# A change to a kernel

A Trainium2 kernel in Tile. Each change is traced through the code before it is run; then its result is given, and at the end why.

## The inputs

From the reference program:

~~~python
kernel_name = 'mk_flamingo_gated_d2_seqx_r4_0fbf85'
~~~

The reference program's inputs, by name, type and shape:

~~~text
x: float32 [4, 512, 256]
ctx_1024: float32 [4, 512, 256]
g_xattn: float32 [2]
g_ffn: float32 [2]
L0_xattn_Wq: float32 [256, 256]
L0_xattn_bq: float32 [256]
L0_xattn_Wk: float32 [256, 256]
L0_xattn_bk: float32 [256]
L0_xattn_Wv: float32 [256, 256]
L0_xattn_bv: float32 [256]
L0_xattn_Wo: float32 [256, 256]
L0_xattn_bo: float32 [256]
L0_ffn_W1: float32 [1024, 256]
L0_ffn_b1: float32 [1024]
L0_ffn_W2: float32 [256, 1024]
L0_ffn_b2: float32 [256]
L1_xattn_Wq: float32 [256, 256]
L1_xattn_Wk: float32 [256, 256]
L1_xattn_Wv: float32 [256, 256]
L1_ffn_W_router: float32 [256, 4]
L1_ffn_W1: float32 [4, 256, 1024]
L1_ffn_b1: float32 [4, 1024]
L1_ffn_Wo: float32 [1024, 256]
L1_ffn_bo: float32 [256]
L1_ffn_ln_gamma: float32 [256]
L1_ffn_ln_beta: float32 [256]
~~~

## The kernel

This version passes the check below. Parts that the changes do not touch are left out, as marked.

~~~python
from contextlib import ExitStack
import numpy as np
import concourse.bass as bass
import concourse.tile as tile
from concourse import mybir
from concourse.bass import ts
from concourse.masks import make_identity
from concourse._compat import with_exitstack
F32 = mybir.dt.float32
U32 = mybir.dt.uint32
AF = mybir.ActivationFunctionType
ALU = mybir.AluOpType
AX = mybir.AxisListType
PSUM = bass.MemoryType.PSUM
ET = mybir.EngineType
P = 128
B, S, D = 4, 512, 256
H, DK = 16, 16
NT = S // P
NC = D // P
HG = 4
HP = 32
VW = DK + 1
FF, NF = 1024, 8
NE = 4
SCALE = 1.0 / np.sqrt(DK)
DECAY = 0.1
TT = B * NT
T_FULL = 9
T_ALL = TT + NE - 1
LEAD = 6
SLOT = 3.1
SPARE = (DK, 0)
@with_exitstack
def flamingo_kernel(ctx: ExitStack, tc: tile.TileContext, t: dict, out: bass.AP):
# ... lines 36 to 39 left out
    const = ctx.enter_context(tc.tile_pool(name="const", bufs=1))
    wts = ctx.enter_context(tc.tile_pool(name="wts", bufs=2))
    dram = ctx.enter_context(tc.tile_pool(name="dram", bufs=1, space=bass.MemoryType.DRAM))
    sml = ctx.enter_context(tc.tile_pool(name="sml", bufs=4))
    ps = ctx.enter_context(tc.tile_pool(name="ps", bufs=8, space=PSUM))
    def bank_psum(name):
        return ps.tile([P, 512], F32, tag="bank", name=name)
    x = [const.tile([P, NT, D], F32, tag=f"x{b}", name=f"x{b}") for b in range(B)]
    cT = [const.tile([P, NC, S], F32, tag=f"cT{b}", name=f"cT{b}") for b in range(B)]
    def load_x(b):
        nc.sync.dma_start(out=x[b], in_=t["x"][b].rearrange("(n p) d -> p n d", p=P))
    def load_c(b, eng):
        eng.dma_start(out=cT[b], in_=t["ctxT"][b].rearrange("(c p) s -> p c s", p=P))
    def load_attn(layer):
        got = {}
        for src in ("wk", "wv", "wq"):
            w = const.tile([P, NC, D], F32, tag=src, name=f"{src}{layer}")
            nc.sync.dma_start(out=w, in_=t[f"{src}{layer}"].rearrange("(c p) f -> p c f", p=P))
            got[src] = w
        return got
    qkb = const.tile([P, 2, NC], F32, tag="qkb", name="qkb")
    nc.scalar.dma_start(out=qkb, in_=t["qkb"].rearrange("r p t -> p r t"))
    half = const.tile([P, 2], F32, tag="half", name="half")
    nc.scalar.dma_start(out=half, in_=t["half"])
    ext = const.tile([P, 2, 2, NT], F32, tag="ext", name="ext")
    nc.scalar.dma_start(out=ext, in_=t["ext"])
    load_x(0)
    load_c(0, nc.scalar)
    attn_w = [load_attn(0)]
    gates = const.tile([P, 4], F32, tag="gates", name="gates")
    nc.sync.dma_start(out=gates, in_=t["gates"].partition_broadcast(P))
    rows = const.tile([P, 6, D], F32, tag="rows", name="rows")
    nc.sync.dma_start(out=rows, in_=t["rows"].partition_broadcast(P))
    bv0, bo0, b20, bo1, gam1, bet1 = (rows[:, i, :] for i in range(6))
    load_x(1)
    load_c(1, nc.sync)
    wo0 = const.tile([P, NC, D], F32, tag="wo0", name="wo0")
    nc.sync.dma_start(out=wo0, in_=t["wo0"].rearrange("(c p) f -> p c f", p=P))
    b10 = const.tile([P, NF], F32, tag="b10", name="b10")
    nc.sync.dma_start(out=b10, in_=t["b10"])
    def weight_place(name):
        return wts.tile([P, NC * FF + NF], F32, tag="wff", name=name)
    w1f, w2f = (weight_place(name)[:, 0 : NC * FF] for name in ("w1q", "w2q"))
    w1q = w1f.rearrange("p (c f) -> p c f", c=NC)
    w2q = w2f.rearrange("p (c f) -> p c f", c=NF)
    nc.sync.dma_start(out=w1q, in_=t["w10"].rearrange("(c p) f -> p c f", p=P))
    nc.sync.dma_start(out=w2q, in_=t["w20"].rearrange("(c p) f -> p c f", p=P))
    for b in range(2, B):
        load_x(b)
        load_c(b, nc.sync)
    wr = const.tile([P, NC, NE], F32, tag="wr", name="wr")
    nc.sync.dma_start(out=wr, in_=t["wr"].rearrange("(c p) e -> p c e", p=P))
    ident = const.tile([P, P], F32, tag="ident", name="ident")
    make_identity(nc, ident)
    power = const.tile([P, NT], F32, tag="power", name="power")
    nc.gpsimd.memset(power, -0.5)
    warm = const.tile([P, 1], F32, tag="warm", name="warm")
    nc.scalar.activation(warm, power[:, 0:1], AF.Exp)
    att = tc.tile_pool(name="att", bufs=2)
    act = att.__enter__()
    kpos = act.tile([P, S], F32, tag="q2", name="kpos")
    nc.gpsimd.iota(
        kpos, pattern=[[1, S]], base=0, channel_multiplier=0, allow_small_or_imprecise_dtypes=True
    )
    bqk = const.tile([P, 2, NC, 2], F32, tag="bqk", name="bqk")
    for i in range(2):
        for e in range(2):
            nc.vector.tensor_scalar_mul(bqk[:, i, :, e], qkb[:, i, :], half[:, e : e + 1])
    kext = [[], []]
    def key_rows(tt, eng):
        for e in range(2):
            kx = wts.tile([P, S], F32, tag="xg", name=f"kx{tt}{e}", bufs=4)
            beta = sml.tile([P, NT], F32, tag="beta", name=f"beta{tt}{e}")
            eng.tensor_scalar(beta, ext[:, e, 1, :], bqk[:, 1, tt, e : e + 1], None, ALU.add)
            for kt in range(NT):
                eng.tensor_scalar(
                    kx[:, ts(kt, P)], kpos[:, ts(kt, P)], ext[:, e, 0, kt : kt + 1],
                    beta[:, kt : kt + 1], ALU.mult, ALU.add,
                )
            kext[tt].append(kx)
    key_rows(0, nc.vector)
    tok = sml.tile([P, NT], F32, tag="tokpos", name="tokpos", bufs=1)
    nc.gpsimd.iota(
        tok, pattern=[[-P, NT]], base=0, channel_multiplier=-1, allow_small_or_imprecise_dtypes=True
    )
    m_sb = [[], []]
    def maxima_places(layer):
        for e in range(2):
            m = act.tile([P, NT, HG, HP], F32, tag=f"m{layer}{e}", name=f"m{layer}{e}", bufs=1)
            nc.gpsimd.memset(m, 0.0)
            if layer == 0:
                for n in range(NT):
                    r = SPARE[e] + 1 + n
                    nc.gpsimd.memset(m[:, n, :, r : r + 1], -1.0)
                    nc.gpsimd.tensor_copy(
                        m[:, n, :, r + NT : r + NT + 1],
                        tok[:, n : n + 1].unsqueeze(1).to_broadcast([P, HG, 1]),
                    )
            m_sb[layer].append(m)
    def counting(shape, pattern, base, up, name):
        c = const.tile([P, *shape], F32, tag=name, name=name)
        nc.gpsimd.iota(
            c, pattern=pattern, base=base, channel_multiplier=up,
            allow_small_or_imprecise_dtypes=True,
        )
        return c
    dec = const.tile([P, P], F32, tag="dec", name="dec")
    tg = const.tile([P, 4], F32, tag="tg", name="tg")
    gx0, gx1, gf0, gf1 = (tg[:, i : i + 1] for i in range(4))
    def decay():
        nc.gpsimd.iota(
            dec, pattern=[[1, P]], base=0, channel_multiplier=-1,
            allow_small_or_imprecise_dtypes=True,
        )
        nc.scalar.activation(tg, gates, AF.Tanh)
        nc.scalar.activation(dec, dec, AF.Abs)
        nc.scalar.activation(dec, dec, AF.Exp, scale=-DECAY)
    VC = H * VW + HP - VW
    v_sb = []
    def value_places():
        for i in range(2):
            v = act.tile([P, NT, VC + 1], F32, tag=f"v{i}", name=f"v{i}", bufs=1)
            nc.gpsimd.memset(v, 0.0)
            vh = v[:, :, 0 : H * VW].rearrange("p n (h w) -> p n h w", w=VW)
            for n in range(NT):
                nc.gpsimd.memset(vh[:, n, :, DK : DK + 1], 1.0)
            v_sb.append((v, vh))
    kone = const.tile([P, 2], F32, tag="kone", name="kone")
    ones = const.tile([P, P], F32, tag="ones", name="ones")
    before = const.tile([P, P], F32, tag="before", name="before")
    order = const.tile([P, NT, NE], F32, tag="order", name="order")
    made = {}
    count = const.tile([P, TT + 1, NE], F32, tag="count", name="count")
    def other_constants():
        nc.gpsimd.memset(kone, 1.0)
        nc.gpsimd.tensor_tensor(kone, kone, half, ALU.subtract)
        nc.gpsimd.memset(ones, 1.0)
        nc.gpsimd.memset(before, 1.0)
        nc.gpsimd.affine_select(
            before, before, pattern=[[1, P]], base=-1, channel_multiplier=-1,
            compare_op=ALU.is_ge, fill=0.0,
        )
        for e in range(NE):
            nc.gpsimd.memset(order[:, :, e : e + 1], float(NE - e))
        made["from_one"] = counting([P], [[1, P]], 1, 0, "from_one")
        made["tiles_of"] = counting([TT], [[P, TT]], 0, 0, "tiles_of")
        made["token"] = counting([TT], [[P, TT]], 1, 1, "token")
        made["part"] = counting([1], [[0, 1]], 0, 1, "part")
        nc.gpsimd.memset(count[:, 0, :], 0.0)
        for row, g in ((bo0, gx0), (b20, gf0), (gam1, gf1), (bet1, gf1)):
            nc.vector.tensor_scalar_mul(row, row, g)
    def quantize(flat, name):
        thr = sml.tile([P, 2], F32, tag="qthr", name=f"qthr_{name}")
        part = sml.tile([P, 4], F32, tag="qpart", name=f"qpart_{name}")
        def total(i):
            return lambda: nc.vector.tensor_reduce(
                part[:, i : i + 1], flat[:, ts(i, 512)], AX.X, ALU.add, apply_absolute_value=True
            )
        def limits():
            nc.vector.tensor_reduce(part[:, 0:1], part, AX.X, ALU.add)
            tot = bank_psum(f"qtot_{name}")
            nc.tensor.matmul(tot[:, 0:1], lhsT=ones, rhs=part[:, 0:1], start=True, stop=True)
            mean = sml.tile([P, 1], F32, tag="qmean", name=f"qmean_{name}")
            nc.vector.tensor_scalar(mean, tot[:, 0:1], 1.0 / (D * FF), 1e-5, ALU.mult, ALU.add)
            nc.vector.tensor_scalar(thr[:, 0:1], mean, 0.5, None, ALU.mult)
            nc.vector.tensor_scalar(thr[:, 1:2], mean, -0.5, None, ALU.mult)
        negs = {}
        def under(i):
            def run():
                negs[i] = wts.tile([P, 512], F32, tag="h", name=f"neg_{name}{i}", bufs=8)
                nc.gpsimd.tensor_scalar(negs[i], flat[:, ts(i, 512)], thr[:, 1:2], None, ALU.is_lt)
            return run
        def over(i):
            def run():
                w = flat[:, ts(i, 512)]
                nc.vector.scalar_tensor_tensor(w, w, thr[:, 0:1], negs[i], ALU.is_gt, ALU.subtract)
            return run
        return [
            *((total(i), 0, int(i > 0)) for i in range(4)), (limits, 0.2, 1),
            *((f(i), 0, 1) for i in range(4) for f in (under, over)),
        ]
    def moments(src, eps, name):
        k = src.shape[1]
        mv = sml.tile([P, NT, 2], F32, tag="mv", name=f"mv_{name}")[:, 0:k, :]
        for n in range(k):
            st = sml.tile([P, 6], F32, tag="st", name=f"st_{name}{n}")
            nc.vector.bn_stats(st, src[:, n, :])
            nc.vector.bn_aggr(mv[:, n, :], st)
        var = sml.tile([P, NT], F32, tag="var", name=f"var_{name}")[:, 0:k]
        nc.gpsimd.tensor_scalar(var, mv[:, :, 1], eps, None, ALU.add)
        rstd = sml.tile([P, NT], F32, tag="rstd", name=f"rstd_{name}")[:, 0:k]
        nc.gpsimd.tensor_tensor(rstd, var, power[:, 0:k], ALU.pow)
        fix = sml.tile([P, NT], F32, tag="fix", name=f"fix_{name}")[:, 0:k]
        nc.gpsimd.tensor_tensor(fix, rstd, rstd, ALU.mult)
        nc.gpsimd.tensor_tensor(fix, fix, var, ALU.mult)
        nc.gpsimd.tensor_scalar(fix, fix, -0.5, 1.5, ALU.mult, ALU.add)
        nc.gpsimd.tensor_tensor(rstd, rstd, fix, ALU.mult)
        return mv, rstd
    def layernorm(src, dst, eps, name, eng=None):
        mv, rstd = moments(src, eps, name)
        for n in range(NT):
            (eng or nc.gpsimd).tensor_scalar(
                dst[:, n, :], src[:, n, :], mv[:, n, 0:1], rstd[:, n : n + 1], ALU.subtract, ALU.mult
            )
    def transposed(src, dst, name):
        for c in range(NC):
            pt = bank_psum(f"pt_{name}{c}")
            for n in range(NT):
                nc.tensor.transpose(pt[:, ts(n, P)], src[:, n, ts(c, P)], ident)
            (nc.scalar.copy if c == 0 else nc.vector.tensor_copy)(dst[:, c, :], pt)
    def residual(b, n0, operand, chunks, w, g, name):
        py = bank_psum(f"py_{name}{n0}").rearrange("p (j d) -> p j d", d=D)
        for n in range(2):
            for c in range(chunks):
                nc.tensor.matmul(
                    py[:, n, :], lhsT=operand(c, n0 + n), rhs=w[:, c, :],
                    start=(c == 0), stop=(c == chunks - 1),
                )
        xs = x[b][:, n0 : n0 + 2, :]
        nc.vector.scalar_tensor_tensor(xs, py, g, xs, ALU.mult, ALU.add)
    groups = [(layer, b, g // 2, g % 2) for layer in range(2) for b in range(B) for g in range(4)]
    xTs, qs, ks, q2s, pos, os_ = {}, {}, {}, {}, {}, {}
    ps_exp = {}
    def prepare(layer, b, eng=None):
        nm = f"a{layer}_{b}"
        st = {}
        def norm():
            st["xn"] = act.tile([P, NT, D], F32, tag="xn", name=f"xn_{nm}")
            layernorm(x[b], st["xn"], 1e-5, nm, eng)
        def turn():
            xTs[layer, b] = act.tile([P, NC, S], F32, tag="xT", name=f"xT_{nm}", bufs=3)
            transposed(st["xn"], xTs[layer, b], nm)
        def values(n0):
            def run():
                wv = attn_w[layer]["wv"]
                vh = v_sb[b % 2][1]
                pv = bank_psum(f"pv{nm}{n0}")
                for n in range(2):
                    for c in range(NC):
                        nc.tensor.matmul(
                            pv[:, ts(n, D)], lhsT=cT[b][:, c, ts(n0 + n, P)], rhs=wv[:, c, :],
                            start=(c == 0), stop=(c == NC - 1),
                        )
                for n in range(2):
                    to = vh[:, n0 + n, :, 0:DK]
                    of = pv[:, ts(n, D)].rearrange("p (h d) -> p h d", d=DK)
                    if layer == 0:
                        nc.vector.tensor_tensor(
                            to, of, bv0.rearrange("p (h d) -> p h d", d=DK), ALU.add
                        )
                    elif n == 0:
                        nc.scalar.activation(to, of, AF.Relu)
                    else:
                        nc.vector.tensor_scalar(to, of, 0.0, None, ALU.max)
            return run
        return [(norm, 0, 0), (turn, 0.9, 2)], [(values(0), 1.75, 0), (values(2), 1.75, 0)]
    def project(layer, b, tt):
        nm = f"{layer}_{b}{tt}"
        def product(w, src, name):
            pp = bank_psum(f"{name}{nm}")
            for c in range(NC):
                nc.tensor.matmul(
                    pp, lhsT=attn_w[layer][w][:, c, ts(tt, P)], rhs=src[:, c, :],
                    start=(c == 0), stop=(c == NC - 1),
                )
            return pp
        def keys():
            pk = product("wk", cT[b], "pk")
            for e in range(2):
                k = act.tile([P, S], F32, tag="k", name=f"k{nm}{e}", bufs=5)
                h = half[:, e : e + 1]
                if layer == 0:
                    nc.vector.scalar_tensor_tensor(k, pk, h, kext[tt][e], ALU.mult, ALU.add)
                elif e == 0:
                    nc.scalar.activation(k, pk, AF.Relu, bias=kone[:, e : e + 1], scale=h)
                else:
                    nc.vector.tensor_scalar(k, pk, h, kone[:, e : e + 1], ALU.mult, ALU.max)
                ks[layer, b, tt, e] = k
        def queries():
            pq = product("wq", xTs[layer, b], "pq")
            for e in range(2):
                q = act.tile([P, S], F32, tag="q", name=f"q{nm}{e}", bufs=4)
                h = half[:, e : e + 1]
                if layer == 0 and e == 0:
                    nc.scalar.activation(q, pq, AF.Identity, bias=bqk[:, 0, tt, e : e + 1], scale=h)
                elif layer == 0:
                    nc.vector.tensor_scalar(q, pq, h, bqk[:, 0, tt, e : e + 1], ALU.mult, ALU.add)
                elif e == 0:
                    nc.scalar.activation(q, pq, AF.Relu, scale=h)
                else:
                    nc.vector.tensor_scalar(q, pq, h, 0.0, ALU.mult, ALU.max)
                qs[layer, b, tt, e] = q
        return [(keys, 1.75, 1), (queries, 1.75, 0)]
    def score(out_, lhs, rhs, i, n):
        r = slice(i * HP, (i + 1) * HP)
        nc.tensor.matmul(out_, lhsT=lhs[r, ts(n, P)], rhs=rhs[r, :], start=True, stop=True)
    def maxima(v, pair):
        g = groups[v // NT]
        n = v % NT
        pm = [bank_psum(f"pm{v}{pair}{i}") for i in range(2)]
        for i in range(2):
            score(pm[i], qs[g], ks[g], 2 * pair + i, n)
        m = m_sb[g[0]][g[3]]
        r = SPARE[g[3]]
        def drain():
            for i in range(2):
                nc.vector.tensor_reduce(m[:, n, 2 * pair + i, r : r + 1], pm[i], AX.X, ALU.max)
        return drain
    def weights(u, pair):
        g = groups[u // NT]
        kt = u % NT
        psc = [bank_psum(f"psc{u}{pair}{i}") for i in range(2)]
        for i in range(2):
            score(psc[i], ks[g], q2s[g], 2 * pair + i, kt)
        def drain():
            p = act.tile([P, 2, S], F32, tag="p", name=f"p{u}{pair}", bufs=10)
            for i in range(2):
                nc.scalar.activation(p[:, i, :], psc[i], AF.Exp, scale=SCALE)
            if g[0] == 0:
                d = p[:, :, ts(kt, P)]
                nc.gpsimd.tensor_tensor(d, d, dec.unsqueeze(1).to_broadcast([P, 2, P]), ALU.mult)
            ps_exp[u, pair] = p
        return drain
    def scores(u, vs):
        ms = [(maxima, v, pair) for v in vs for pair in range(2)]
        ws = [(weights, u, 1 - pair) for pair in range(2)] if 0 <= u < n_units else []
        while ms or ws:
            if ms and ws:
                quad = [ms.pop(0), ws.pop(0)]
            else:
                left = ms or ws
                quad = [left.pop(0), left.pop(0)]
            for drain in [f(w, pair) for f, w, pair in quad]:
                drain()
    def weighted(s):
        layer, b, tt, e = groups[s]
        po = bank_psum(f"po{s}")
        for kt in range(NT):
# ... lines 378 to 384 left out
        pos[s] = act.tile([P, S], F32, tag="oT", name=f"oT{s}")
        nc.scalar.copy(pos[s], po)
    def turned(shifted, divided):
        if shifted is not None:
            g = groups[shifted]
            m = m_sb[g[0]][g[3]]
            pm = bank_psum(f"pmT{shifted}")
            for n in range(NT):
                nc.tensor.transpose(pm[:, ts(n, P)], m[:, n].rearrange("p h w -> p (h w)"), ident)
            q2s[g] = act.tile([P, S], F32, tag="q2", name=f"q2_{shifted}")
            nc.vector.tensor_tensor(q2s[g], qs[g], pm, ALU.subtract)
        if divided is not None:
            layer, b, tt, e = groups[divided]
            pn = bank_psum(f"pn{divided}")
            for n in range(NT):
                nc.tensor.transpose(pn[:, ts(n, P)], pos[divided][:, ts(n, P)], ident)
            pn = pn.rearrange("p (n h w) -> p n h w", h=HG, w=HP)
            rec = sml.tile([P, NT, HG], F32, tag="rec", name=f"rec{divided}")
            nc.vector.reciprocal(rec, pn[:, :, :, DK])
            if layer == 1:
                nc.vector.tensor_scalar_mul(rec, rec, gx1)
            if (tt, e) == (0, 0):
                os_[layer, b] = act.tile([P, NT, D], F32, tag="o", name=f"o{layer}_{b}")
            ov = os_[layer, b].rearrange("p n (t i e d) -> p n t i e d", t=NC, i=HG, e=2)
            nc.vector.tensor_tensor(
                ov[:, :, tt, :, e, :], pn[:, :, :, 0:DK],
                rec.unsqueeze(3).to_broadcast([P, NT, HG, DK]), ALU.mult,
            )
            if layer == 1 and (tt, e) == (1, 1):
                eng = nc.vector if b == B - 1 else nc.gpsimd
                eng.tensor_tensor(x[b], x[b], os_[layer, b], ALU.add)
    def ffn0(b):
        st = {}
        def turn_o():
            st["oT"] = act.tile([P, NC, S], F32, tag="xT", name=f"oTT{b}", bufs=3)
            nc.gpsimd.tensor_tensor(
                x[b], x[b], bo0.unsqueeze(1).to_broadcast([P, NT, D]), ALU.add
            )
            transposed(os_[0, b], st["oT"], f"o{b}")
        def product(n0):
            return lambda: residual(
                b, n0, lambda c, n: st["oT"][:, c, ts(n, P)], NC, wo0, gx0, f"wo{b}"
            )
        def norm():
            st["xn"] = act.tile([P, NT, D], F32, tag="xn", name=f"xn_f0_{b}")
            layernorm(x[b], st["xn"], 1e-5, f"f0_{b}")
            nc.gpsimd.tensor_tensor(
                x[b], x[b], b20.unsqueeze(1).to_broadcast([P, NT, D]), ALU.add
            )
        def turn():
            st["xT"] = act.tile([P, NC, S], F32, tag="xT", name=f"xTf0_{b}", bufs=3)
            transposed(st["xn"], st["xT"], f"f0_{b}")
        def hidden(f):
            def run():
                ph = bank_psum(f"ph{b}{f}")
                for c in range(NC):
                    nc.tensor.matmul(
                        ph, lhsT=w1q[:, c, ts(f, P)], rhs=st["xT"][:, c, :],
                        start=(c == 0), stop=(c == NC - 1),
                    )
                h = st["h", f] = wts.tile([P, S], F32, tag="h", name=f"h{b}{f}", bufs=8)
                if f % 2 == 0:
                    nc.scalar.activation(h, ph, AF.Relu, bias=b10[:, f : f + 1])
                else:
                    nc.vector.tensor_scalar(h, ph, b10[:, f : f + 1], 0.0, ALU.add, ALU.max)
            return run
        def output(n2):
            return lambda: residual(
                b, n2, lambda c, n: st["h", c][:, ts(n, P)], NF, w2q, gf0, f"f0{b}"
            )
# ... lines 455 to 459 left out
    rows_d = dram.tile([B * S, 2 * D], F32, tag="rows_d", name="rows_d")
    onehot = const.tile([P, TT, NE], F32, tag="onehot", name="onehot")
    rank = const.tile([P, TT, NE], F32, tag="rank", name="rank")
    taken = const.tile([P, NE], F32, tag="taken", name="taken")
    get = const.tile([P, T_ALL], U32, tag="get", name="get")
    put = const.tile([P, T_ALL], U32, tag="put", name="put")
    wrow = const.tile([P, T_ALL], U32, tag="wrow", name="wrow")
    def route(b, eng=None):
        st = {}
        def norm():
            st["xn"] = act.tile([P, NT, D], F32, tag="xn", name=f"xn_f1_{b}")
            layernorm(x[b], st["xn"], 1e-5, f"f1_{b}", eng)
            (eng or nc.gpsimd).tensor_tensor(
                x[b], x[b], bet1.unsqueeze(1).to_broadcast([P, NT, D]), ALU.add
            )
            rd = rows_d[b * S : (b + 1) * S, :].rearrange("(n p) d -> p n d", p=P)
            nc.sync.dma_start(out=rd[:, :, 0:D], in_=st["xn"])
            nc.sync.dma_start(out=rd[:, :, D : 2 * D], in_=x[b])
        def turn():
            st["xT"] = act.tile([P, NC, S], F32, tag="xT", name=f"xTf1_{b}", bufs=3)
            transposed(st["xn"], st["xT"], f"f1_{b}")
        def logits():
            plg = bank_psum(f"plg{b}")[:, 0 : NT * NE].rearrange("p (n e) -> p n e", e=NE)
            for n in range(NT):
                for c in range(NC):
                    nc.tensor.matmul(
                        plg[:, n, :], lhsT=st["xT"][:, c, ts(n, P)], rhs=wr[:, c, :],
                        start=(c == 0), stop=(c == NC - 1),
                    )
            top = sml.tile([P, NT], F32, tag="top", name=f"top{b}")
            nc.vector.tensor_reduce(top, plg, AX.X, ALU.max)
            oh = onehot[:, ts(b, NT), :]
            nc.vector.tensor_tensor(oh, plg, top.unsqueeze(2).to_broadcast([P, NT, NE]), ALU.is_ge)
            nc.vector.tensor_tensor(oh, oh, order, ALU.mult)
            nc.vector.tensor_reduce(top, oh, AX.X, ALU.max)
            nc.vector.tensor_tensor(oh, oh, top.unsqueeze(2).to_broadcast([P, NT, NE]), ALU.is_equal)
        def ranks():
            prk = bank_psum(f"prk{b}")[:, 0 : 2 * NT * NE].rearrange(
                "p (i n e) -> p i n e", i=2, e=NE
            )
            oh = onehot[:, ts(b, NT), :]
            for i, m in enumerate((before, ones)):
                nc.tensor.matmul(prk[:, i], lhsT=m, rhs=oh, start=True, stop=True)
            for n in range(NT):
                k = b * NT + n
                nc.vector.tensor_tensor(count[:, k + 1, :], count[:, k, :], prk[:, 1, n, :], ALU.add)
            nc.vector.tensor_tensor(
                rank[:, ts(b, NT), :], prk[:, 0], count[:, b * NT : (b + 1) * NT, :], ALU.add
            )
        return [(norm, 0, 1), (turn, 0.9, 2), (logits, 1.8, 1), (ranks, 0.5, 1)]
    def dispatch(second):
        tiles = (TT, T_ALL - T_FULL) if second else ((B - 1) * NT, T_FULL)
        K, T = tiles
        j0 = T_FULL if second else 0
        nm = f"d{int(second)}"
        st = {}
        def small(shape, tag):
            return sml.tile([P, *shape], F32, tag=f"d_{tag}", name=f"{tag}_{nm}", bufs=1)
        def across(v, *shape):
            return v.to_broadcast([P, *shape])
# ... lines 520 to 589 left out
        def picked(k0):
            def run():
                sel = act.tile([P, 4, P], F32, tag="oT", name=f"sel_{nm}{k0}")
                nc.vector.tensor_tensor(
                    sel, across(made["from_one"].unsqueeze(1), 4, P),
                    across(st["row1"][:, k0 : k0 + 4].unsqueeze(2), 4, P), ALU.is_equal,
                )
                st["sel", k0] = sel
            return run
# ... lines 599 to 628 left out
    xg, wg = {}, {}
    def fetch(j):
        have = (B if j >= T_FULL else B - 1) * S
        xg[j] = wts.tile([P, 2 * D], F32, tag="xg", name=f"xg{j}", bufs=4)
        nc.gpsimd.indirect_dma_start(
            out=xg[j], out_offset=None, in_=rows_d[0:have, :],
            in_offset=bass.IndirectOffsetOnAxis(ap=get[:, j : j + 1], axis=0),
            bounds_check=have - 1, oob_is_err=False,
        )
        if j % 5 < 2:
            wg[j] = weight_place(f"wg{j}")
        else:
            wg[j] = act.tile([P, NC * FF + NF], F32, tag="wg", name=f"wg{j}", bufs=3)
        nc.gpsimd.indirect_dma_start(
            out=wg[j], out_offset=None, in_=t["w1e"],
            in_offset=bass.IndirectOffsetOnAxis(ap=wrow[:, j : j + 1], axis=0),
            bounds_check=NE * P - 1, oob_is_err=False,
        )
    n_units = len(groups) * NT
    chains = []
    def chain(steps, start, end, after=None):
        last = [end] * len(steps)
        for i in range(len(steps) - 2, -1, -1):
            last[i] = last[i + 1] - max(steps[i + 1][2], 1 if steps[i][1] and steps[i + 1][1] else 0)
        c = dict(steps=list(zip(steps, last)), ready=start, after=after, done=None)
        chains.append(c)
        return c
    def first_unit(layer, b):
        return 4 * NT * (B * layer + b)
    ffn = None
    ffns = []
    for b in range(B):
        ffn = chain(ffn0(b), 4 * NT * (b + 1) + 3, first_unit(1, b) - 15, ffn)
        ffns.append(ffn)
    for layer in range(2):
        for b in range(B):
            u0 = first_unit(layer, b)
            lead, values = prepare(layer, b)
            if u0:
                chain(
                    [*lead, *project(layer, b, 0)], u0 - 14, u0 - LEAD - 2,
                    ffns[b] if layer else None,
                )
                chain(values, u0 - 8, u0 + 2)
            chain(project(layer, b, 1), u0 - 4, u0)
    quant = chain(quantize(w1f, "w1"), 3, 17)
    chain(quantize(w2f, "w2"), 9, 31, quant)
    routes = [chain(route(b), first_unit(1, b + 1) + 4, first_unit(1, b + 1) + 12) for b in range(B - 1)]
    listed = chain(dispatch(False), n_units - 10, n_units - 4, routes[-1])
    chain([(lambda j=j: fetch(j), 0, 0) for j in range(2)], n_units - 6, n_units - 1, listed)
    def slot(u):
        used = 0.0
        if u >= NT and u % NT == 0:
            weighted(u // NT - 1)
            used += 3.5
        if u % NT == 2 and u > 0:
            s = u // NT
            turned(s + 1 if s + 1 < len(groups) else None, s - 1 if s > 0 else None)
            used += 1.0
        while True:
            can = []
            for c in chains:
                if not c["steps"] or c["ready"] > u:
                    continue
                a = c["after"]
                if a is not None and (a["steps"] or a["done"] >= u):
                    continue
                (job, cost, _), last = c["steps"][0]
                if last <= u or cost == 0 or used + cost / 2 < SLOT:
                    can.append((last, len(can), c))
            if not can:
                return
            c = min(can, key=lambda i: i[:2])[2]
            (job, cost, _), last = c["steps"].pop(0)
            job()
            used += cost
            c["done"] = u
            if c["steps"]:
                c["ready"] = u + c["steps"][0][0][2]
    lead, values = prepare(0, 0, nc.vector)
    lead[0][0]()
    maxima_places(0)
    key_rows(1, nc.gpsimd)
    value_places()
    keys, queries = project(0, 0, 0)
    keys[0]()
    decay()
    values[0][0]()
    lead[1][0]()
    queries[0]()
    values[1][0]()
    for u in range(-NT, n_units):
        if u == 0:
            turned(0, None)
            other_constants()
        if u == 4:
            maxima_places(1)
        if u == first_unit(0, B - 1) + 1:
            attn_w.append(load_attn(1))
        vs = [u + NT] if u < 0 else [2 * u + NT, 2 * u + NT + 1] if u < LEAD - NT else [u + LEAD]
        scores(u, [v for v in vs if v < n_units])
        slot(u)
    assert not any(c["steps"] for c in chains), [c for c in chains if c["steps"]]
    def turn_tile(j):
        pt = bank_psum(f"ptx{j}")[:, 0 : NC * P]
        for c in range(NC):
            nc.tensor.transpose(pt[:, ts(c, P)], xg[j][:, ts(c, P)], ident)
        xs[j] = wts.tile([P, NC, P], F32, tag="xs", name=f"xs{j}", bufs=2)
        nc.scalar.copy(xs[j], pt.rearrange("p (c n) -> p c n", c=NC))
    xs, hs, ys = {}, {}, {}
    last = len(groups) - 1
    turn_tile(0)
    weighted(last)
    turned(None, last)
    att.__exit__(None, None, None)
    act = ctx.enter_context(tc.tile_pool(name="moe", bufs=2))
    wo1 = act.tile([P, NF, D], F32, tag="wo1", name="wo1", bufs=1)
    nc.sync.dma_start(out=wo1, in_=t["wo1"].rearrange("(c p) f -> p c f", p=P))
    fetch(2)
    norm3, turn3, logits3, ranks3 = (job for job, *_ in route(B - 1, nc.vector))
    lists, token_places, by_tile, *parts = (job for job, *_ in dispatch(True))
    norm3()
    later = {
# ... lines 752 to 754 left out
    def hidden_tile(j):
        w = wg[j][:, 0 : NC * FF].rearrange("p (c f) -> p c f", c=NC)
        for f2 in range(2):
            ha = wts.tile([P, NF // 2, P], F32, tag="h", name=f"ha{j}{f2}", bufs=8)
# ... lines 759 to 772 left out
    def output_tile(j):
        y = ys[j] = wts.tile([P, S], F32, tag="h", name=f"y{j}", bufs=8)[:, 0:D]
        nc.vector.tensor_tensor(y, xg[j][:, 0:D], bo1, ALU.add)
        py = bank_psum(f"pyf1_{j}")[:, 0:D]
        for f in range(NF):
            nc.tensor.matmul(
                py, lhsT=hs[j, f // 4][:, f % 4, :], rhs=wo1[:, f, :],
                start=(f == 0), stop=(f == NF - 1),
            )
        nc.vector.tensor_tensor(y, y, py, ALU.add)
    def norm_tile(j):
        y = ys[j]
        st = sml.tile([P, 6], F32, tag="st", name=f"st_y{j}")
        nc.vector.bn_stats(st, y)
        mv = sml.tile([P, NT, 2], F32, tag="mv", name=f"mv_y{j}")
        nc.vector.bn_aggr(mv[:, 0, :], st)
        var, rstd, fix = (sml.tile([P, NT], F32, tag=v, name=f"{v}_y{j}") for v in ("var", "rstd", "fix"))
# ... lines 790 to 800 left out
    def put_tile(j):
        nc.gpsimd.indirect_dma_start(
            out=out.rearrange("b s d -> (b s) d"),
            out_offset=bass.IndirectOffsetOnAxis(ap=put[:, j : j + 1], axis=0),
            in_=ys.pop(j), in_offset=None, bounds_check=B * S - 1, oob_is_err=False,
        )
    for j in range(T_ALL + 2):
# ... lines 808 to 818 left out
        if j + 3 < T_ALL:
            assert j + 3 < T_FULL or not later
            fetch(j + 3)
def _extra_rows():
    o = np.zeros((HG, HP, 2, 2, NT), np.float32)
    for e in range(2):
        o[:, SPARE[e], e, 1, :] = 1.0
        for n in range(NT):
            for kt in range(NT):
                o[:, SPARE[e] + 1 + n, e, 0, kt] = DECAY / SCALE * np.sign(n - kt)
                o[:, SPARE[e] + 1 + NT + n, e, 1, kt] = -DECAY / SCALE * np.sign(n - kt)
    return o.reshape(P, 2, 2, NT)
def _halves():
    o = np.zeros((HG, 2, DK, 2), np.float32)
    for e in range(2):
        o[:, e, :, e] = 1.0
    return o.reshape(P, 2)
def kernel(**inputs):
    import concourse.bacc as _bacc
    from concourse.bass_utils import run_bass_kernel_spmd as _run
    i = {name: np.asarray(v) for name, v in inputs.items()}
    a = {
        "x": i["x"],
# ... lines 842 to 844 left out
        "wv0": i["L0_xattn_Wv"].T,
        "wo0": i["L0_xattn_Wo"].T,
        "wq1": i["L1_xattn_Wq"].T,
        "wk1": i["L1_xattn_Wk"].T,
        "wv1": i["L1_xattn_Wv"].T,
        "qkb": np.stack(
            [i["L0_xattn_bq"].reshape(NC, P).T, i["L0_xattn_bk"].reshape(NC, P).T]
        ),
        "half": _halves(),
        "ext": _extra_rows(),
        "rows": np.stack(
            [
                i["L0_xattn_bv"], i["L0_xattn_bo"], i["L0_ffn_b2"],
                i["L1_ffn_bo"], i["L1_ffn_ln_gamma"], i["L1_ffn_ln_beta"],
            ]
        ),
        "gates": np.concatenate([i["g_xattn"], i["g_ffn"]]),
        "w10": i["L0_ffn_W1"].T,
        "b10": i["L0_ffn_b1"].reshape(NF, P).T,
        "w20": i["L0_ffn_W2"].T,
        "wr": i["L1_ffn_W_router"],
        "w1e": np.concatenate(
            [
                i["L1_ffn_W1"].reshape(NE, NC, P, FF).transpose(0, 2, 1, 3).reshape(NE * P, NC * FF),
                i["L1_ffn_b1"].reshape(NE, NF, P).transpose(0, 2, 1).reshape(NE * P, NF),
            ],
            axis=1,
        ),
        "wo1": i["L1_ffn_Wo"],
    }
    nc = _bacc.Bacc("TRN2", target_bir_lowering=False, num_devices=1)
    arrays, aps = {}, {}
    for name, v in a.items():
        arrays[f"in_{name}_dram"] = np.ascontiguousarray(v)
        aps[name] = nc.dram_tensor(f"in_{name}_dram", v.shape, F32, kind="ExternalInput").ap()
    out = nc.dram_tensor("out_dram", (B, S, D), F32, kind="ExternalOutput").ap()
# ... lines 881 to 885 left out
~~~

## The check

Each version is built for the chip and then run in the instruction-level simulator with its race detector on. The run must end, and the outputs must be finite and agree with the reference within bounds. A version can fail by a data race, a semaphore race, a deadlock, NaN or inf, wrong values, a read of memory that it has not written, or a refusal by the build. The simulator fills memory that was never written with NaN and refuses most reads of bytes that still belong to an earlier tile. Tile gives a tile its slot at its first write; tiles of one tag take their slots in the order in which the code first writes them, while other ready work may be reordered; a deadlock over slots is found when the kernel is built.

## Change 1, to the kernel above

~~~diff
--- before.py
+++ after.py
@@ -57,22 +57,22 @@
             nc.sync.dma_start(out=w, in_=t[f"{src}{layer}"].rearrange("(c p) f -> p c f", p=P))
             got[src] = w
         return got
-    qkb = const.tile([P, 2, NC], F32, tag="qkb", name="qkb")
-    nc.scalar.dma_start(out=qkb, in_=t["qkb"].rearrange("r p t -> p r t"))
-    half = const.tile([P, 2], F32, tag="half", name="half")
-    nc.scalar.dma_start(out=half, in_=t["half"])
-    ext = const.tile([P, 2, 2, NT], F32, tag="ext", name="ext")
-    nc.scalar.dma_start(out=ext, in_=t["ext"])
+    cols = const.tile([P, 3 * NC + 2 + 4 * NT], F32, tag="cols", name="cols")
+    nc.scalar.dma_start(out=cols, in_=t["cols"])
+    qkb = cols[:, 0 : 2 * NC].rearrange("p (r t) -> p r t", t=NC)
+    bvc = cols[:, 2 * NC : 3 * NC]
+    half = cols[:, 3 * NC : 3 * NC + 2]
+    ext = cols[:, 3 * NC + 2 :].rearrange("p (e i n) -> p e i n", e=2, i=2)
     load_x(0)
     load_c(0, nc.scalar)
     attn_w = [load_attn(0)]
     gates = const.tile([P, 4], F32, tag="gates", name="gates")
     nc.sync.dma_start(out=gates, in_=t["gates"].partition_broadcast(P))
-    rows = const.tile([P, 6, D], F32, tag="rows", name="rows")
-    nc.sync.dma_start(out=rows, in_=t["rows"].partition_broadcast(P))
-    bv0, bo0, b20, bo1, gam1, bet1 = (rows[:, i, :] for i in range(6))
     load_x(1)
     load_c(1, nc.sync)
+    rows = const.tile([P, 5, D], F32, tag="rows", name="rows")
+    nc.sync.dma_start(out=rows, in_=t["rows"].partition_broadcast(P))
+    bo0, b20, bo1, gam1, bet1 = (rows[:, i, :] for i in range(5))
     wo0 = const.tile([P, NC, D], F32, tag="wo0", name="wo0")
     nc.sync.dma_start(out=wo0, in_=t["wo0"].rearrange("(c p) f -> p c f", p=P))
     b10 = const.tile([P, NF], F32, tag="b10", name="b10")
@@ -102,22 +102,21 @@
         kpos, pattern=[[1, S]], base=0, channel_multiplier=0, allow_small_or_imprecise_dtypes=True
     )
     bqk = const.tile([P, 2, NC, 2], F32, tag="bqk", name="bqk")
-    for i in range(2):
-        for e in range(2):
-            nc.vector.tensor_scalar_mul(bqk[:, i, :, e], qkb[:, i, :], half[:, e : e + 1])
-    kext = [[], []]
-    def key_rows(tt, eng):
-        for e in range(2):
-            kx = wts.tile([P, S], F32, tag="xg", name=f"kx{tt}{e}", bufs=4)
-            beta = sml.tile([P, NT], F32, tag="beta", name=f"beta{tt}{e}")
-            eng.tensor_scalar(beta, ext[:, e, 1, :], bqk[:, 1, tt, e : e + 1], None, ALU.add)
-            for kt in range(NT):
-                eng.tensor_scalar(
-                    kx[:, ts(kt, P)], kpos[:, ts(kt, P)], ext[:, e, 0, kt : kt + 1],
-                    beta[:, kt : kt + 1], ALU.mult, ALU.add,
-                )
-            kext[tt].append(kx)
-    key_rows(0, nc.vector)
+    kext = {}
+    def query_key_biases():
+        for i in range(2):
+            for e in range(2):
+                nc.vector.tensor_scalar_mul(bqk[:, i, :, e], qkb[:, i, :], half[:, e : e + 1])
+    def key_rows(tt, e, eng):
+        kx = wts.tile([P, S], F32, tag="xg", name=f"kx{tt}{e}", bufs=4)
+        beta = sml.tile([P, NT], F32, tag="beta", name=f"beta{tt}{e}")
+        eng.tensor_scalar(beta, ext[:, e, 1, :], bqk[:, 1, tt, e : e + 1], None, ALU.add)
+        for kt in range(NT):
+            eng.tensor_scalar(
+                kx[:, ts(kt, P)], kpos[:, ts(kt, P)], ext[:, e, 0, kt : kt + 1],
+                beta[:, kt : kt + 1], ALU.mult, ALU.add,
+            )
+        kext[tt, e] = kx
     tok = sml.tile([P, NT], F32, tag="tokpos", name="tokpos", bufs=1)
     nc.gpsimd.iota(
         tok, pattern=[[-P, NT]], base=0, channel_multiplier=-1, allow_small_or_imprecise_dtypes=True
@@ -146,24 +145,22 @@
     dec = const.tile([P, P], F32, tag="dec", name="dec")
     tg = const.tile([P, 4], F32, tag="tg", name="tg")
     gx0, gx1, gf0, gf1 = (tg[:, i : i + 1] for i in range(4))
+    nc.gpsimd.iota(
+        dec, pattern=[[1, P]], base=0, channel_multiplier=-1, allow_small_or_imprecise_dtypes=True
+    )
     def decay():
-        nc.gpsimd.iota(
-            dec, pattern=[[1, P]], base=0, channel_multiplier=-1,
-            allow_small_or_imprecise_dtypes=True,
-        )
         nc.scalar.activation(tg, gates, AF.Tanh)
         nc.scalar.activation(dec, dec, AF.Abs)
         nc.scalar.activation(dec, dec, AF.Exp, scale=-DECAY)
     VC = H * VW + HP - VW
     v_sb = []
-    def value_places():
-        for i in range(2):
-            v = act.tile([P, NT, VC + 1], F32, tag=f"v{i}", name=f"v{i}", bufs=1)
-            nc.gpsimd.memset(v, 0.0)
-            vh = v[:, :, 0 : H * VW].rearrange("p n (h w) -> p n h w", w=VW)
-            for n in range(NT):
-                nc.gpsimd.memset(vh[:, n, :, DK : DK + 1], 1.0)
-            v_sb.append((v, vh))
+    def value_places(i):
+        v = act.tile([P, NT, VC + 1], F32, tag=f"v{i}", name=f"v{i}", bufs=1)
+        nc.gpsimd.memset(v, 0.0)
+        vh = v[:, :, 0 : H * VW].rearrange("p n (h w) -> p n h w", w=VW)
+        for n in range(NT):
+            nc.gpsimd.memset(vh[:, n, :, DK : DK + 1], 1.0)
+        v_sb.append((v, vh))
     kone = const.tile([P, 2], F32, tag="kone", name="kone")
     ones = const.tile([P, P], F32, tag="ones", name="ones")
     before = const.tile([P, P], F32, tag="before", name="before")
@@ -186,15 +183,25 @@
         made["token"] = counting([TT], [[P, TT]], 1, 1, "token")
         made["part"] = counting([1], [[0, 1]], 0, 1, "part")
         nc.gpsimd.memset(count[:, 0, :], 0.0)
-        for row, g in ((bo0, gx0), (b20, gf0), (gam1, gf1), (bet1, gf1)):
-            nc.vector.tensor_scalar_mul(row, row, g)
+        for row, g in ((b20, gf0), (gam1, gf1), (bet1, gf1)):
+            nc.gpsimd.tensor_scalar(row, row, g, None, ALU.mult)
+    def output_bias():
+        bvm = sml.tile([P, NC, P], F32, tag="bvm", name="bvm", bufs=1)
+        nc.gpsimd.tensor_copy(bvm, bvc.unsqueeze(2).to_broadcast([P, NC, P]))
+        pb = bank_psum("pbv")[:, 0:D]
+        for c in range(NC):
+            nc.tensor.matmul(
+                pb, lhsT=bvm[:, c, :], rhs=wo0[:, c, :], start=(c == 0), stop=(c == NC - 1)
+            )
+        nc.vector.tensor_tensor(bo0, bo0, pb, ALU.add)
+        nc.gpsimd.tensor_scalar(bo0, bo0, gx0, None, ALU.mult)
     def quantize(flat, name):
         thr = sml.tile([P, 2], F32, tag="qthr", name=f"qthr_{name}")
         part = sml.tile([P, 4], F32, tag="qpart", name=f"qpart_{name}")
-        def total(i):
-            return lambda: nc.vector.tensor_reduce(
-                part[:, i : i + 1], flat[:, ts(i, 512)], AX.X, ALU.add, apply_absolute_value=True
-            )
+        def totals():
+            for i in range(4):
+                dump = wts.tile([P, 512], F32, tag="h", name=f"abs_{name}{i}", bufs=8)
+                nc.scalar.activation(dump, flat[:, ts(i, 512)], AF.Abs, accum_out=part[:, i : i + 1])
         def limits():
             nc.vector.tensor_reduce(part[:, 0:1], part, AX.X, ALU.add)
             tot = bank_psum(f"qtot_{name}")
@@ -215,28 +222,53 @@
                 nc.vector.scalar_tensor_tensor(w, w, thr[:, 0:1], negs[i], ALU.is_gt, ALU.subtract)
             return run
         return [
-            *((total(i), 0, int(i > 0)) for i in range(4)), (limits, 0.2, 1),
+            (totals, 0, 0), (limits, 0.2, 1),
             *((f(i), 0, 1) for i in range(4) for f in (under, over)),
         ]
-    def moments(src, eps, name):
+    def moments(src, eps, name, soon=False, sums=False):
         k = src.shape[1]
         mv = sml.tile([P, NT, 2], F32, tag="mv", name=f"mv_{name}")[:, 0:k, :]
-        for n in range(k):
-            st = sml.tile([P, 6], F32, tag="st", name=f"st_{name}{n}")
-            nc.vector.bn_stats(st, src[:, n, :])
-            nc.vector.bn_aggr(mv[:, n, :], st)
         var = sml.tile([P, NT], F32, tag="var", name=f"var_{name}")[:, 0:k]
-        nc.gpsimd.tensor_scalar(var, mv[:, :, 1], eps, None, ALU.add)
+        if sums:
+            tot = sml.tile([P, 2, NT], F32, tag="tot", name=f"tot_{name}", bufs=2)
+            neg = sml.tile([P, NT], F32, tag="negm", name=f"negm_{name}", bufs=2)
+            dump = wts.tile([P, D], F32, tag="h", name=f"dump_{name}", bufs=8)
+            for n in range(k):
+                nc.scalar.activation(dump, src[:, n, :], AF.Identity, accum_out=tot[:, 0, n : n + 1])
+            nc.gpsimd.tensor_scalar(neg, tot[:, 0, :], -1.0 / D, None, ALU.mult)
+            nc.gpsimd.tensor_scalar(mv[:, :, 0], tot[:, 0, :], 1.0 / D, None, ALU.mult)
+            for n in range(k):
+                nc.scalar.activation(
+                    dump, src[:, n, :], AF.Square, bias=neg[:, n : n + 1],
+                    accum_out=tot[:, 1, n : n + 1],
+                )
+            nc.gpsimd.tensor_scalar(var, tot[:, 1, :], 1.0 / D, eps, ALU.mult, ALU.add)
+        else:
+            for n in range(k):
+                st = sml.tile([P, 6], F32, tag="st", name=f"st_{name}{n}")
+                nc.vector.bn_stats(st, src[:, n, :])
+                nc.vector.bn_aggr(mv[:, n, :], st)
+            (nc.vector if soon else nc.gpsimd).tensor_scalar(var, mv[:, :, 1], eps, None, ALU.add)
         rstd = sml.tile([P, NT], F32, tag="rstd", name=f"rstd_{name}")[:, 0:k]
         nc.gpsimd.tensor_tensor(rstd, var, power[:, 0:k], ALU.pow)
         fix = sml.tile([P, NT], F32, tag="fix", name=f"fix_{name}")[:, 0:k]
-        nc.gpsimd.tensor_tensor(fix, rstd, rstd, ALU.mult)
-        nc.gpsimd.tensor_tensor(fix, fix, var, ALU.mult)
-        nc.gpsimd.tensor_scalar(fix, fix, -0.5, 1.5, ALU.mult, ALU.add)
-        nc.gpsimd.tensor_tensor(rstd, rstd, fix, ALU.mult)
+        eng = nc.vector if soon else nc.gpsimd
+        def step():
+            eng.tensor_tensor(fix, rstd, rstd, ALU.mult)
+            eng.tensor_tensor(fix, fix, var, ALU.mult)
+            eng.tensor_scalar(fix, fix, -0.5, 1.5, ALU.mult, ALU.add)
+            eng.tensor_tensor(rstd, rstd, fix, ALU.mult)
+        if soon:
+            return mv, rstd, step
+        step()
         return mv, rstd
-    def layernorm(src, dst, eps, name, eng=None):
-        mv, rstd = moments(src, eps, name)
+    def layernorm(src, dst, eps, name, eng=None, sums=False, meanwhile=None):
+        if meanwhile:
+            mv, rstd, step = moments(src, eps, name, soon=True)
+            meanwhile()
+            step()
+        else:
+            mv, rstd = moments(src, eps, name, sums=sums)
         for n in range(NT):
             (eng or nc.gpsimd).tensor_scalar(
                 dst[:, n, :], src[:, n, :], mv[:, n, 0:1], rstd[:, n : n + 1], ALU.subtract, ALU.mult
@@ -260,12 +292,12 @@
     groups = [(layer, b, g // 2, g % 2) for layer in range(2) for b in range(B) for g in range(4)]
     xTs, qs, ks, q2s, pos, os_ = {}, {}, {}, {}, {}, {}
     ps_exp = {}
-    def prepare(layer, b, eng=None):
+    def prepare(layer, b, eng=None, meanwhile=None):
         nm = f"a{layer}_{b}"
         st = {}
         def norm():
             st["xn"] = act.tile([P, NT, D], F32, tag="xn", name=f"xn_{nm}")
-            layernorm(x[b], st["xn"], 1e-5, nm, eng)
+            layernorm(x[b], st["xn"], 1e-5, nm, eng, layer == 0 and b > 0, meanwhile)
         def turn():
             xTs[layer, b] = act.tile([P, NC, S], F32, tag="xT", name=f"xT_{nm}", bufs=3)
             transposed(st["xn"], xTs[layer, b], nm)
@@ -280,14 +312,15 @@
                             pv[:, ts(n, D)], lhsT=cT[b][:, c, ts(n0 + n, P)], rhs=wv[:, c, :],
                             start=(c == 0), stop=(c == NC - 1),
                         )
+                if layer == 0:
+                    nc.scalar.copy(
+                        vh[:, n0 : n0 + 2, :, 0:DK], pv.rearrange("p (n h d) -> p n h d", n=2, d=DK)
+                    )
+                    return
                 for n in range(2):
                     to = vh[:, n0 + n, :, 0:DK]
                     of = pv[:, ts(n, D)].rearrange("p (h d) -> p h d", d=DK)
-                    if layer == 0:
-                        nc.vector.tensor_tensor(
-                            to, of, bv0.rearrange("p (h d) -> p h d", d=DK), ALU.add
-                        )
-                    elif n == 0:
+                    if n == 0:
                         nc.scalar.activation(to, of, AF.Relu)
                     else:
                         nc.vector.tensor_scalar(to, of, 0.0, None, ALU.max)
@@ -306,10 +339,12 @@
         def keys():
             pk = product("wk", cT[b], "pk")
             for e in range(2):
+                if (tt, e) not in kext:
+                    key_rows(tt, e, nc.vector)
                 k = act.tile([P, S], F32, tag="k", name=f"k{nm}{e}", bufs=5)
                 h = half[:, e : e + 1]
                 if layer == 0:
-                    nc.vector.scalar_tensor_tensor(k, pk, h, kext[tt][e], ALU.mult, ALU.add)
+                    nc.vector.scalar_tensor_tensor(k, pk, h, kext[tt, e], ALU.mult, ALU.add)
                 elif e == 0:
                     nc.scalar.activation(k, pk, AF.Relu, bias=kone[:, e : e + 1], scale=h)
                 else:
@@ -320,10 +355,8 @@
             for e in range(2):
                 q = act.tile([P, S], F32, tag="q", name=f"q{nm}{e}", bufs=4)
                 h = half[:, e : e + 1]
-                if layer == 0 and e == 0:
+                if layer == 0:
                     nc.scalar.activation(q, pq, AF.Identity, bias=bqk[:, 0, tt, e : e + 1], scale=h)
-                elif layer == 0:
-                    nc.vector.tensor_scalar(q, pq, h, bqk[:, 0, tt, e : e + 1], ALU.mult, ALU.add)
                 elif e == 0:
                     nc.scalar.activation(q, pq, AF.Relu, scale=h)
                 else:
@@ -664,15 +697,22 @@
         for b in range(B):
             u0 = first_unit(layer, b)
             lead, values = prepare(layer, b)
-            if u0:
+            if (layer, b) == (0, 1):
+                early = lead.pop(0)[0]
+                lead[0] = (*lead[0][:2], 0)
+                chain([*values, *lead, *project(layer, b, 0)], -NT + 2, u0 - LEAD - 2)
+            elif u0:
                 chain(
                     [*lead, *project(layer, b, 0)], u0 - 14, u0 - LEAD - 2,
                     ffns[b] if layer else None,
                 )
                 chain(values, u0 - 8, u0 + 2)
             chain(project(layer, b, 1), u0 - 4, u0)
-    quant = chain(quantize(w1f, "w1"), 3, 17)
-    chain(quantize(w2f, "w2"), 9, 31, quant)
+    (totals1, *_), *quant1 = quantize(w1f, "w1")
+    (totals2, *_), *quant2 = quantize(w2f, "w2")
+    quant = chain(quant1, 4, 17)
+    chain(quant2, 12, 29, quant)
+    chain([(output_bias, 0.9, 0)], 6, 14)
     routes = [chain(route(b), first_unit(1, b + 1) + 4, first_unit(1, b + 1) + 12) for b in range(B - 1)]
     listed = chain(dispatch(False), n_units - 10, n_units - 4, routes[-1])
     chain([(lambda j=j: fetch(j), 0, 0) for j in range(2)], n_units - 6, n_units - 1, listed)
@@ -705,19 +745,25 @@
             c["done"] = u
             if c["steps"]:
                 c["ready"] = u + c["steps"][0][0][2]
-    lead, values = prepare(0, 0, nc.vector)
+    maxima_places(0)
+    value_places(0)
+    query_key_biases()
+    lead, values = prepare(0, 0, nc.vector, lambda: key_rows(0, 0, nc.vector))
+    keys, queries = project(0, 0, 0)
     lead[0][0]()
-    maxima_places(0)
-    key_rows(1, nc.gpsimd)
-    value_places()
-    keys, queries = project(0, 0, 0)
+    key_rows(1, 0, nc.gpsimd)
+    key_rows(1, 1, nc.gpsimd)
+    value_places(1)
+    decay()
     keys[0]()
-    decay()
-    values[0][0]()
     lead[1][0]()
     queries[0]()
-    values[1][0]()
+    chain(values, -NT, -NT + 1)
     for u in range(-NT, n_units):
+        if u == -NT + 1:
+            early()
+            totals1()
+            totals2()
         if u == 0:
             turned(0, None)
             other_constants()
@@ -847,14 +893,16 @@
         "wq1": i["L1_xattn_Wq"].T,
         "wk1": i["L1_xattn_Wk"].T,
         "wv1": i["L1_xattn_Wv"].T,
-        "qkb": np.stack(
-            [i["L0_xattn_bq"].reshape(NC, P).T, i["L0_xattn_bk"].reshape(NC, P).T]
+        "cols": np.concatenate(
+            [
+                i["L0_xattn_bq"].reshape(NC, P).T, i["L0_xattn_bk"].reshape(NC, P).T,
+                i["L0_xattn_bv"].reshape(NC, P).T, _halves(), _extra_rows().reshape(P, 4 * NT),
+            ],
+            axis=1,
         ),
-        "half": _halves(),
-        "ext": _extra_rows(),
         "rows": np.stack(
             [
-                i["L0_xattn_bv"], i["L0_xattn_bo"], i["L0_ffn_b2"],
+                i["L0_xattn_bo"], i["L0_ffn_b2"],
                 i["L1_ffn_bo"], i["L1_ffn_ln_gamma"], i["L1_ffn_ln_beta"],
             ]
         ),
~~~

### Trace

1. The hunks in order.
- `cols` [P, 24] replaces `qkb`, `half`, `ext` and adds `bvc`; `rows` shrinks to 5 rows.
- `bqk` moves into `query_key_biases`; `key_rows` becomes per (tt, e), tags "xg", "beta".
- The `dec` iota is hoisted; `value_places(i)` is split.
- Row scalings move to GpSimd; new `output_bias` (tag "bvm", one "bank").
- `totals` uses ScalarE Abs with `accum_out`, four "h" dumps each.
- `moments` gains `sums` (tags "tot", "negm", "h") and `soon`.
- Layer-0 values and queries go to ScalarE.
- Chains, prologue order and host arrays change.

2. Layout of `cols`. Host: bq 0:2, bk 2:4, bv 4:6, halves 6:8, ext 8:24. Kernel: `qkb` 0:4 as (r, t), `bvc` 4:6, `half` 6:8, `ext` 8:24 as (e, i, n). `_extra_rows` is (P, e, i, n). `rows` unpacks five names in the host's order. The indices agree.

3. Folding bv. The ones column of `vh` gives the denominator from the same `p` as the numerator, so o with bias equals o + bv. `bvm[p, c, m] = bv[c*128+p]`, so `pb[m, d]` = Σ bv[f]·wo0[f, d] on every row. Then `bo0 = (bo0 + pb)·gx0`. Is `bo0` scaled twice? It left the list in `other_constants`, so once. `tg` is written in `decay()` beforehand. The chain runs in units 6..14; the reader `turn_o` has ready = 16+3 = 19. `pb` is read by VectorE, and GpSimd touches SBUF only.

4. `sums` moments. tot0 = Σx, `neg` = −mean, Square gives (x − mean)², var = tot1/256 + eps. `mv[:, :, 0]` is written and `mv[:, :, 1]` is not read. `sums` holds only in `prepare`, where k = 4, so all of `tot` is written. In the `soon` path `step()` follows `meanwhile()` and precedes the normalising reads.

5. `kext` and names. (0,0) comes from `meanwhile` after `query_key_biases()`. (1,0) and (1,1) are explicit, and (0,1) comes lazily in `keys[0]()`. That is four tiles in four "xg" slots, as before. `v_sb[1]` exists before the loop. `early` and `totals1/2` are bound once.

6. Value buffers. `values(0,1)` writes `v_sb[1]`, while groups 0..3 read `v_sb[0]`. `values(0,0)` is forced at u = −3 (last = [−4, −3]), before `weighted(0)` at u = 4. The copy shapes are [P,2,16,16] on both sides.

7. Is `turn` of (0,1) emitted before `early()` sets `st["xn"]`? The chain becomes ready at u = −2 and `early()` runs at u = −3, so the key exists.

8. How early does that chain run? Steps: v0 1.75, v2 1.75, turn 0.9 (delay 0), keys 1.75 (delay 1), queries 1.75. Lasts are 4, 5, 6, 7, 8.
- u = −2: used 0. `u % NT == 2` but `u > 0` is false. v0 runs (0.875 < 3.1), then v2 (1.75 + 0.875 = 2.625). used = 3.5, and turn fails.
- u = −1: turn runs; ready becomes 0. `project(0,0,1)` (start −4, end 0, lasts −1, 0) competes.
- That chain at u = −4: values have last −4, forced, used 1.75. Next min last is values(2) at −3, 2.625 < 3.1, which runs; used 3.5. keys(0,0,1) fails.
- u = −3: keys(0,0,1) runs, then queries (2.625 < 3.1). Both finish.
- u = 0: keys(0,1,0) runs, then queries(0,1,0) with delay 0 at 2.625 < 3.1.

So the k and q tiles of (0,1,0) are written at u = 0. In the old code the chain started at u0 − 14 = 2 with norm, turn at ≥ 4 and keys at ≥ 5.

9. Tag "k", bufs = 5. Tiles: k(0,0,0,e0), e1, k(0,0,1,e0), e1 fill four slots. At u = 0, k(0,1,0,e0) takes the fifth, and e1 needs a release. The first k is last read by `weights(u)` for u = 0..3 (`score(psc[i], ks[g], q2s[g], ...)`, g = groups[u//4]). The sixth tile's write is emitted in slot(0), before the weights of u = 1..3. The write waits for instructions that come later in the program.

10. Tag "q", bufs = 4. Four tiles are written by u = −3. The fifth and sixth come at u = 0.
- q of group 0 is last read in `turned(0, None)` at u = 0, so the fifth can be placed.
- The sixth needs group 1's q, last read by `turned(1, None)` in slot(2) and by maxima v = 4..7 (u = 0 gives 4, 5; u = 1 gives 6, 7).

That reader also comes later in the program.

11. Is waiting on later work a deadlock? Ready work may be reordered, but tiles of one tag are first written in code order. "bank" has 8 slots.
- `pk` stays live until k e1 is written, and `pq` until q e1 is written. Both were already written at u = 0, so they hold 2 banks.
- Later banks (`psc`, `pm`, `pmT1`) follow in order through the 6 left.
- Drain of `psc`: "p" tiles, bufs = 10, two per unit. u = 0..3 gives 8, which fit. Group 0's k is released after u = 3.
- Drain of `pm`: reduces into `m`, no slot needed.
- `turned(1)`: "q2" has bufs 2. `kpos` is released after the key rows, and q2_0 is live, so q2_1 gets a slot. Group 1's q is released.

No cycle forms. The next k and q tiles (project(0,1,1)) start at u = 12, when groups 0 and 1 are finished for k. Group 2's k is released after u = 11, so live k tiles at 12 are groups 3, 4, 5 plus two new ones, five in all. Live q tiles are 4, 5 plus two new ones.

12. Tag "xT", bufs = 3: xT(0,0) is freed after queries at u = −3 and xT(0,1) is written at u = −1. "xn", bufs = 2: the second tile is `early`'s. Both fit.

13. Tag "h", bufs = 8. At u = −3: `dump_a0_1`, then 4 + 4 Abs dumps, nine tiles. Each has writers only, and is released after them, so the ninth waits for the first. "qpart" has two live of 4 slots. `totals2` reads `w2f` before `over` rewrites it: quant2 starts at 12, and Tile tracks the write after read. `limits` reads `part` at u ≥ 4, after the totals. Schedule: quant1 has nine steps, lasts 9..17, and quant2 lasts 21..29, before the first `hidden` and `output` deadlines as before. The step list of `ffn0` is left out.

14. Legality. ScalarE reads PSUM in the copy and Identity; the Trainium skill's page "ScalarE: Activation LUTs" says cheap functions such as abs, identity and copy are in every set, and that an accumulator output is available. In layer 0, `pq` and `pv` are now read by one engine only. Whether each `accum_out` starts from zero, the Trainium skill does not say; each instruction writes its own column.

15. Space. `rows` frees 1024 B in "const". "sml" adds bvm 1024 B, tot 2×32 B and negm 2×16 B before padding. Net growth is small, and the total cannot be formed from the printed lines.

16. Weighing. No fault follows on every schedule. The riskiest new access is the sixth "k" and "q" write at u = 0, which waits for readers emitted later. It is closed by the six free banks of `bufs=8` and by `bufs=10` on "p", which let those readers run. A slot deadlock at build or a space refusal remain the possible failures. The forecast is a pass.

Verdict before the run: it passes the check (chance of passing: 66 in 100).

### Result

The version deadlocked.

~~~text
DeadlockException: Deadlock detected!
Tile wk1_2695 (needed by I-2696, InstDMACopy from kernel.py::57) is waiting for a slot of tag 'wk' of pool 'const' (bufs=1); all of that tag's slots are held by wk0_83.
Tile wv1_2697 (needed by I-2698, InstDMACopy from kernel.py::57) is waiting for a slot of tag 'wv' of pool 'const' (bufs=1); all of that tag's slots are held by wv0_85.
Tile wq1_2699 (needed by I-2700, InstDMACopy from kernel.py::57) is waiting for a slot of tag 'wq' of pool 'const' (bufs=1); all of that tag's slots are held by wq0_87.
Tile k0_101_482 (needed by I-483, InstTensorScalarPtr from kernel.py::347) is waiting for a slot of tag 'k' of pool 'att' (bufs=5); all of that tag's slots are held by k0_000_235, k0_001_244, k0_010_349, k0_011_351, k0_100_480.
Tile q0_101_489 (needed by I-490, InstActivation from kernel.py::359) is waiting for a slot of tag 'q' of pool 'att' (bufs=4); all of that tag's slots are held by q0_001_264, q0_010_356, q0_011_358, q0_100_487.
Tile psc100_509 (needed by I-511, InstMatmult from kernel.py::368) is waiting for a slot of tag 'bank' of pool 'ps' (bufs=8); all of that tag's slots are held by pk0_10_477, pm600_491, pm601_492, pm610_505, pm611_506, pq0_10_484, psc110_495, psc111_496.
If the tiles on a line above must be live at the same time, raise bufs= for their tag or give some of them another tag.
  line 929, in kernel: with tile.TileContext(nc) as tc:
~~~

## Trying a fix

Steps 9 and 10 found the waits: `k0_101` needs `k0_000`, read until `weights(3)`; `q0_101` needs `q0_001`, read until `turned(1, None)` at u = 2. Step 11 let later drains pass these waiting writes. The bank line contradicts it: `pm600` and `psc110` stay undrained and `psc100` finds no bank.

~~~diff
--- before.py
+++ after.py
@@ -226,19 +226,20 @@
             *((f(i), 0, 1) for i in range(4) for f in (under, over)),
         ]
-    def moments(src, eps, name, soon=False, sums=False):
+    def moments(src, eps, name, soon=False, sums=None):
         k = src.shape[1]
         mv = sml.tile([P, NT, 2], F32, tag="mv", name=f"mv_{name}")[:, 0:k, :]
         var = sml.tile([P, NT], F32, tag="var", name=f"var_{name}")[:, 0:k]
-        if sums:
+        if sums is not None:
             tot = sml.tile([P, 2, NT], F32, tag="tot", name=f"tot_{name}", bufs=2)
             neg = sml.tile([P, NT], F32, tag="negm", name=f"negm_{name}", bufs=2)
-            dump = wts.tile([P, D], F32, tag="h", name=f"dump_{name}", bufs=8)
             for n in range(k):
-                nc.scalar.activation(dump, src[:, n, :], AF.Identity, accum_out=tot[:, 0, n : n + 1])
+                nc.scalar.activation(
+                    sums[:, n, :], src[:, n, :], AF.Identity, accum_out=tot[:, 0, n : n + 1]
+                )
             nc.gpsimd.tensor_scalar(neg, tot[:, 0, :], -1.0 / D, None, ALU.mult)
             nc.gpsimd.tensor_scalar(mv[:, :, 0], tot[:, 0, :], 1.0 / D, None, ALU.mult)
             for n in range(k):
                 nc.scalar.activation(
-                    dump, src[:, n, :], AF.Square, bias=neg[:, n : n + 1],
+                    sums[:, n, :], src[:, n, :], AF.Square, bias=neg[:, n : n + 1],
                     accum_out=tot[:, 1, n : n + 1],
                 )
@@ -269,5 +270,5 @@
             step()
         else:
-            mv, rstd = moments(src, eps, name, sums=sums)
+            mv, rstd = moments(src, eps, name, sums=dst if sums else None)
         for n in range(NT):
             (eng or nc.gpsimd).tensor_scalar(
@@ -701,5 +702,6 @@
                 early = lead.pop(0)[0]
                 lead[0] = (*lead[0][:2], 0)
-                chain([*values, *lead, *project(layer, b, 0)], -NT + 2, u0 - LEAD - 2)
+                turned_early = chain([*values, *lead], -NT + 2, NT)
+                chain(project(layer, b, 0), NT, u0 - LEAD - 2, turned_early)
             elif u0:
                 chain(
~~~

From u = 4 both old readers are already emitted, so the sixth k and q find slots; `values` and `turn` stay early, and the projection still ends by u = 8. The same slip was likely for the `dump` of tag "h", first written near u = 34 while eight hidden tiles may await `output`, so it now uses `dst`, with no added space. ScalarE then makes the first "xn" write. A space refusal or a later slot fault remains possible, but a pass is likelier. Chance of passing: 76 in 100.

The patched version passed the check.

The build now finds a slot for every tile, and the run in the simulator passes; nothing was run on a chip. The patch cures the fault and keeps `values` and `turn` early, but gives up projecting (0,1,0) at u = 0. Raising `bufs` for "k" and "q" would be another place only if space were given up elsewhere. The `dump` hunk was a guess that rests on left-out lines of `ffn0`; its need is not proven. The try also misplaces the first `dump`: it is written in `early()` at u = -3, the next for b = 2 at u = 18, and the one near u = 34, which may meet hidden tiles, is that of b = 3.

## Why change 1 failed

The rule that decides the case is that tiles live together must fit `bufs`, unless every release that a waiting write needs can run without that write. At u = 0 six "k" tiles were needed against 5: those of groups 0 to 3 and the new pair. The "q" tile of group 0 is released after `turned(0, None)`, so that tag needs the tiles of groups 1 to 3 and the new pair, five against 4. The message's holders agree with both counts.

Two banks are pinned by the projection's products. At u = 1 the first two of the three quads of `scores` ask for eight more, against six free, and the seventh belongs to a score that reads group 0's k. The drains that would free the six likely stand behind the stalled writes: the reduces on VectorE, the Exp on ScalarE.

Before the change, the start `u0 - 14` and the delays 2 and 1 kept these writes at u ≥ 5, after the last readers.

On a chip. The build stops while the instructions are being ordered, so no program exists and nothing reaches a chip.

The trace in hindsight. Steps 8 to 10 found the right place, and the message confirms their counts. Step 11 went wrong: "Later banks (`psc`, `pm`, `pmT1`) follow in order through the 6 left" and "No cycle forms." It checked only whether each drain needs a slot ("reduces into `m`, no slot needed") and did not look at the engines: the "k" write and the `pm` reduce are both `nc.vector`; the layer-0 "q" write and the `psc` Exp are both `nc.scalar`, the e = 1 write through this change. Running `scores` by hand for u = 1 gives four banks per quad and three quads, so the six are used up inside the second quad, at a reader of group 0's k. Step 16's "closed by the six free banks" is therefore false; no printed line guaranteed those releases.

To carry over. When a change moves a producer earlier in the emitted order, count the live tiles of each tag it writes at the new point. If a write must wait for readers emitted later, check which PSUM banks it pins and, where the order on its engine is fixed (here by `tc.manual_schedule`), whether the drains of the following banks share its engine before counting those banks as free.
